# A change to a kernel

A Trainium2 kernel in Tile for eight cores. Each change is traced through the code before it is run; then its result is given, and at the end why.

## The inputs

From the reference program:

~~~python
kernel_name = 'mk_sandwich_d1_jaxref_r8_5c4851'
_drawn_inputs = setup_float32
def setup_float32(seed: int=0):
    np.random.seed(seed)
    _w = jnp.asarray
    def _L0_attn_setup():
        import jax, jax.numpy as jnp
        import numpy as np
        B, L, IN_DIM = (4, 256, 128)
        H, D = (16, 64)
        OUT_DIM = 128
        key = jax.random.key(0)
        k1, k2, k3 = jax.random.split(key, 3)
        inputs = jax.random.normal(k1, (B, L, IN_DIM), dtype=jnp.float32)
        W_qkv = jax.random.normal(k2, (IN_DIM, 3 * H * D), dtype=jnp.float32) * IN_DIM ** (-0.5)
        W_out = jax.random.normal(k3, (H * D, OUT_DIM), dtype=jnp.float32) * (H * D) ** (-0.5)
        return {'inputs': inputs, 'W_qkv': W_qkv, 'W_out': W_out}
    _L0_attn_in = _L0_attn_setup()
    def _L0_ffn_setup():
        import jax, jax.numpy as jnp
        import numpy as np
        D_MODEL = 128
        D_FF = 512
        N_EXPERTS = 8
        INIT_SCALE = 0.1
        def _trunc_normal(key, shape, std):
            return std * jax.random.truncated_normal(key, -2.0, 2.0, shape, dtype=jnp.float32)
        key = jax.random.key(0)
        ks = jax.random.split(key, 5)
        x = jax.random.normal(ks[0], (4, 128, D_MODEL), dtype=jnp.float32)
        router_W = _trunc_normal(ks[1], (D_MODEL, N_EXPERTS), INIT_SCALE / np.sqrt(D_MODEL))
        router_b = jnp.zeros((N_EXPERTS,), dtype=jnp.float32)
        W1 = _trunc_normal(ks[2], (N_EXPERTS, D_MODEL, D_FF), INIT_SCALE / np.sqrt(D_MODEL))
        b1 = jnp.zeros((N_EXPERTS, D_FF), dtype=jnp.float32)
        W2 = _trunc_normal(ks[3], (N_EXPERTS, D_FF, D_MODEL), INIT_SCALE / np.sqrt(D_FF))
        b2 = jnp.zeros((N_EXPERTS, D_MODEL), dtype=jnp.float32)
        return {'x': x, 'router_W': router_W, 'router_b': router_b, 'W1': W1, 'b1': b1, 'W2': W2, 'b2': b2}
    _L0_ffn_in = _L0_ffn_setup()
    _d = {'L0_attn_inputs': _L0_attn_in['inputs'], 'L0_attn_W_qkv': _L0_attn_in['W_qkv'], 'L0_attn_W_out': _L0_attn_in['W_out'], 'L0_ffn_router_W': _L0_ffn_in['router_W'], 'L0_ffn_router_b': _L0_ffn_in['router_b'], 'L0_ffn_W1': _L0_ffn_in['W1'], 'L0_ffn_b1': _L0_ffn_in['b1'], 'L0_ffn_W2': _L0_ffn_in['W2'], 'L0_ffn_b2': _L0_ffn_in['b2']}
    _x0 = _d['L0_attn_inputs']
    _d['L0_attn_inputs'] = jax.random.normal(jax.random.fold_in(jax.random.key(0), 1), (2, 1024, 128), dtype=_x0.dtype)
    del _x0
    return _d
def setup_float32(seed=0):
    import zlib
    import numpy as np
    out = dict(_drawn_inputs(seed))
    spreads = {'L0_ffn_router_b': (0.0, 0.1), 'L0_ffn_b1': (0.0, 0.1), 'L0_ffn_b2': (0.0, 0.1)}
    factors = {}
    for name, (base, spread) in spreads.items():
        noise = np.random.default_rng([zlib.crc32(name.encode()), seed]).standard_normal(out[name].shape)
        drawn = base * np.exp(spread * noise) if base else spread * noise
        out[name] = jnp.asarray(drawn.astype(out[name].dtype))
    for name, factor in factors.items():
        out[name] = (out[name] * factor).astype(out[name].dtype)
    return out
def setup_inputs():
    return {k: jnp.asarray(v).astype(jnp.bfloat16) for k, v in setup_float32(0).items()}
~~~

## The kernel

This version passes the check below.

~~~python
from contextlib import ExitStack
from concourse import mybir
import concourse.bass as bass
from concourse.masks import make_identity
F32 = mybir.dt.float32
F16 = mybir.dt.float16
BF = mybir.dt.bfloat16
U32 = mybir.dt.uint32
AF = mybir.ActivationFunctionType
ALU = mybir.AluOpType
GROUPS = [list(range(8))]
BANK = 2048
def input_shard_spec():
    return {"L0_attn_inputs": (None, ("core_a", "core_b", "hbm"), None)}
def kernel(tc, ins, outs):
    nc = tc.nc
    x = ins["L0_attn_inputs"]
    wqkv = ins["L0_attn_W_qkv"]
    wout = ins["L0_attn_W_out"]
    rw = ins["L0_ffn_router_W"]
    rb = ins["L0_ffn_router_b"]
    w1 = ins["L0_ffn_W1"]
    b1 = ins["L0_ffn_b1"]
    w2 = ins["L0_ffn_W2"]
    b2 = ins["L0_ffn_b2"]
    out = outs[0]
    with ExitStack() as es:
        cst = es.enter_context(tc.sbuf_pool(name="cst", bufs=1))
        wk = es.enter_context(tc.sbuf_pool(name="wk", bufs=2))
        pP = es.enter_context(tc.sbuf_pool(name="pP", bufs=7))
        ps = es.enter_context(tc.psum_pool(name="ps", bufs=1))
        turn = {"S": 0, "M": 0, "z": 0}
        places = {"S": (0, 2), "M": (6, 7), "z": (0, 1, 2), "O": (4,)}
        def psum(kind, shape, dtype, name):
            n = turn.get(kind, 0)
            turn[kind] = n + 1
            spots = places[kind]
            return ps.tile(shape, dtype, name=f"{name}_{n}", offset=BANK * spots[n % len(spots)])
        xs = cst.tile([128, 2, 128], BF, name="xs")
        nc.sync.dma_start(out=xs[:], in_=x[:, :, :].rearrange("b p d -> p b d"))
        nc.scalar.preload_act_table_set("natural_log_exp_and_others")
        wq = cst.tile([128, 3, 128], BF, name="wq")
        pid = nc.sync.partition_id()
        nc.sync.dma_start(
            out=wq[:],
            in_=wqkv[:, :].rearrange("d (t c) -> d t c", t=3)[:, :, bass.ds(pid * 128, 128)],
        )
        eps = cst.tile([128, 1], F32, name="eps")
        nc.vector.memset(eps[:], 1e-5)
        ident = cst.tile([128, 128], F16, name="ident")
        make_identity(nc, ident[:])
        identf = cst.tile([128, 128], F32, name="identf")
        make_identity(nc, identf[:])
        V = cst.tile([128, 16, 2, 65], F16, name="V")
        nc.gpsimd.memset(V[:, :, :, 64:65], 1.0)
        iota8 = cst.tile([128, 8], F32, name="iota8")
        nc.gpsimd.iota(iota8[:], pattern=[[1, 8]], base=0, channel_multiplier=0, allow_small_or_imprecise_dtypes=True)
        def rstd_of(var, tag):
            r = wk.tile([128, 1], F32, name="r" + tag)
            lnv = wk.tile([128, 1], F32, name="lnv" + tag)
            nc.scalar.activation(lnv[:], var, AF.Ln, bias=eps[:])
            nc.scalar.activation(r[:], lnv[:], AF.Exp, scale=-0.5)
            return r
        def stats(src, tag, pool=None):
            st = wk.tile([128, 6], F32, name="st" + tag)
            mv = (pool or wk).tile([128, 2], F32, name="mv" + tag)
            nc.vector.bn_stats(st[:], src)
            nc.vector.bn_aggr(mv[:], st[:])
            return mv
        XT = [cst.tile([128, 8, 128], F16, name=f"XT{b}") for b in range(2)]
        OT = [cst.tile([128, 8, 128], F16, name=f"OT{b}") for b in range(2)]
        ORx = [cst.tile([128, 8, 128], F16, name=f"OR{b}") for b in range(2)]
        OUTB = [cst.tile([128, 128], BF, name=f"OUTB{b}") for b in range(2)]
        OUTG = [cst.tile([128, 8, 128], BF, name=f"OUTG{b}") for b in range(2)]
        cc = es.enter_context(tc.collective(
            replica_groups=GROUPS,
            shared_outs=[t[:] for t in XT + ORx + OUTG], sems=6))
        def send(k, dst, src, **pat):
            inc = cc.remote_dma_broadcast_einops(dst[:], src[:], remote_sem=cc.sems[k], **pat)
            cc.wait_inc(cc.sems[k], inc, acquire=[dst[:]])
        mvx = []
        for b in range(2):
            mv = stats(xs[:, b, :], f"x{b}", cst)
            mvx.append(mv)
            r = rstd_of(mv[:, 1:2], "x")
            xn = wk.tile([128, 128], F16, name="xn")
            nc.vector.tensor_scalar(xn[:], xs[:, b, :], mv[:, 0:1], r[:], ALU.subtract, ALU.mult)
            pt = psum("M", [128, 128], F16, "pt")
            nc.tensor.transpose(pt[:], xn[:], ident[:])
            xnT = cst.tile([128, 128], F16, name=f"xnT{b}")
            nc.vector.tensor_copy(xnT[:], pt[:])
            send(b, XT[b], xnT, repeat="R p c -> S p R c")
        xf32 = []
        xc32 = []
        for b in range(2):
            t = cst.tile([128, 128], F32, name=f"xf32_{b}")
            nc.gpsimd.tensor_copy(t[:], xs[:, b, :])
            xf32.append(t)
            t = cst.tile([128, 128], F32, name=f"xc32_{b}")
            nc.gpsimd.tensor_scalar(t[:], xs[:, b, :], mvx[b][:, 0:1], None, ALU.subtract)
            xc32.append(t)
        wo = cst.tile([128, 8, 128], BF, name="wo")
        w1s = cst.tile([128, 8, 128, 4], BF, name="w1s")
        w2s = cst.tile([128, 8, 4, 128], BF, name="w2s")
        b1r = cst.tile([128, 128, 4], BF, name="b1r")
        b2r = cst.tile([128, 128], BF, name="b2r")
        sel = cst.tile([128, 8, 128], BF, name="sel")
        nc.gpsimd.memset(b1r[:], 0.0)
        nc.gpsimd.memset(b2r[:], 0.0)
        nc.gpsimd.memset(sel[:], 1.0)
        nc.gpsimd.affine_select(out=sel[:], in_=sel[:], pattern=[[-1, 8], [0, 128]], compare_op=ALU.is_equal, fill=0.0, base=0, channel_multiplier=1)
        b1c = cst.tile([128, 4, 8], F32, name="b1c")
        identb = cst.tile([8, 8], BF, name="identb")
        rwb = cst.tile([128, 8], BF, name="rwb")
        rwf = cst.tile([128, 8], F32, name="rwf")
        rbb = cst.tile([128, 8], BF, name="rbb")
        def load_weights():
            gate = cst.tile([1, 1], F16, name="gate")
            g = nc.sync.dma_start(out=gate[:], in_=XT[1][0:1, 0, 0:1])
            loads = [
                (wo[:], wout[:, :].rearrange("(r p) n -> p r n", p=128)),
                (rwb[:], rw[:, :]),
                (rbb[:], rb[:].unsqueeze(0).to_broadcast([128, 8])),
                (b1r[0:8, :, :], b1[:, :].rearrange("e (p c) -> e p c", c=4)),
                (b2r[0:8, :], b2[:, :]),
            ]
            for e in range(0, 8, 4):
                loads.append((w1s[:, e:e + 4, :, :], w1[e:e + 4, :, :].rearrange("e d (p c) -> d e p c", c=4)))
            for e in range(0, 8, 4):
                loads.append((w2s[:, e:e + 4, :, :], w2[e:e + 4, :, :].rearrange("e (p c) n -> p e c n", c=4)))
            with tc.issue_after(g.ins):
                for dst, src in loads:
                    nc.sync.dma_start(out=dst, in_=src)
            nc.vector.tensor_copy(rwf[:], rwb[:])
            nc.vector.tensor_copy(identb[:], ident[0:8, 0:8])
        def prep_b1():
            pb = psum("M", [128, 4, 8], BF, "pb")
            for c in range(4):
                nc.tensor.transpose(pb[:, c, :], b1r[0:8, :, c], identb[:])
            nc.vector.tensor_copy(b1c[:], pb[:])
        KT = [[cst.tile([128, 512], F16, name=f"KT{b}{c}") for c in range(2)] for b in range(2)]
        QT = [[cst.tile([128, 512], F16, name=f"QT{b}{c}") for c in range(2)] for b in range(2)]
        RC = cst.tile([128, 4, 2, 4], F32, name="RC")
        def proj(b, c, t):
            xc = XT[b][:, 4 * c:4 * c + 4, :].rearrange("p r c -> p (r c)")
            pm = psum("M", [128, 512], F32, "pm")
            nc.tensor.matmul(pm[:], lhsT=wq[:, t, :], rhs=xc, start=True, stop=True)
            nc.vector.tensor_copy((QT, KT)[t][b][c][:], pm[:])
        def proj_first():
            xc = XT[0][:, 0:4, :].rearrange("p r c -> p (r c)")
            parts = []
            for bank, t, lo, hi, eng in ((0, 0, 0, 256, 0), (1, 0, 256, 512, 1), (2, 1, 0, 128, 0), (3, 1, 128, 512, 1)):
                pm = ps.tile([128, 512], F32, name=f"pf{bank}", offset=BANK * bank)
                nc.tensor.matmul(pm[:, 0:hi - lo], lhsT=wq[:, t, :], rhs=xc[:, lo:hi], start=True, stop=True)
                dst = (QT, KT)[t][0][0][:, lo:hi]
                if eng:
                    nc.scalar.copy(dst, pm[:, 0:hi - lo])
                else:
                    nc.vector.tensor_copy(dst, pm[:, 0:hi - lo])
        def projv(b, c):
            pm = psum("M", [128, 4, 128], F32, "pm")
            for t in range(4):
                nc.tensor.matmul(pm[:, t, :], lhsT=XT[b][:, 4 * c + t, :], rhs=wq[:, 2, :], start=True, stop=True)
            blk = 8 * b + 4 * c
            nc.vector.tensor_copy(V[:, blk:blk + 4, :, 0:64], pm[:].rearrange("p t (h e) -> p t h e", h=2))
        steps = []
        for b in range(2):
            for c in range(2):
                js = list(range(4 * c + 4))
                packs = [[(j, 128 * max(0, j - 4 * c))] for j in js[:-2]] + [[(js[-2], 0), (js[-1], 256)]]
                if (b, c) == (1, 1):
                    packs = [packs[i] for i in (0, 4, 5, 6, 1, 2, 3)]
                for i, pk in enumerate(packs):
                    steps.append((b, c, pk, i == 0, i == len(packs) - 1))
        Pt = {}
        otile = {}
        def scores(k):
            b, c, pk, first, last = steps[k]
            s = psum("S", [128, 2, 512], F32, "s")
            for j, col in pk:
                n = 512 - 128 * max(0, j - 4 * c)
                for h in range(2):
                    nc.tensor.matmul(
                        s[:, h, col:col + n],
                        lhsT=KT[b][j // 4][64 * h:64 * h + 64, 128 * (j % 4):128 * (j % 4) + 128],
                        rhs=QT[b][c][64 * h:64 * h + 64, 512 - n:512],
                        start=True, stop=True)
            lo = pk[0][1]
            hi = pk[-1][1] + 512 - 128 * max(0, pk[-1][0] - 4 * c)
            P = pP.tile([128, 2, 512], F16, name="P", tag="P")
            nc.scalar.activation(P[:, :, lo:hi], s[:, :, lo:hi], AF.Exp, scale=0.125)
            for j, col in pk:
                if j >= 4 * c:
                    dg = P[:, :, col:col + 128]
                    nc.gpsimd.affine_select(out=dg, in_=dg, pattern=[[0, 2], [1, 128]], compare_op=ALU.is_ge, fill=0.0, base=0, channel_multiplier=-1)
            Pt[k] = P
        def values(k):
            b, c, pk, first, last = steps[k]
            if first:
                otile[b, c] = psum("O", [128, 2, 512], F32, "o")
            o = otile[b, c]
            P = Pt.pop(k)
            for j, col in pk:
                q0 = max(0, j - 4 * c)
                order = list(range(q0 + 1, 4)) + [q0] if j >= 4 * c else list(range(4))
                for h in range(2):
                    for i, qb in enumerate(order):
                        nc.tensor.matmul(
                            o[:, h, 65 * qb:65 * qb + 65],
                            lhsT=P[:, h, col + 128 * (qb - q0):col + 128 * (qb - q0) + 128],
                            rhs=V[:, 8 * b + j, h, :],
                            start=(j == 0 and i == 0), stop=(last and j == pk[-1][0]), skip_group_check=True)
        onorm = {}
        def normalise(b, c):
            o = otile[b, c]
            oo = o[:, :, 0:260].rearrange("p h (q e) -> p h q e", e=65)
            rc = RC[:, 2 * b + c, :, :]
            nc.vector.reciprocal(rc, oo[:, :, :, 64])
            on = wk.tile([128, 4, 2, 64], F16, name="on")
            for q in range(0, 4, 2):
                nc.vector.tensor_tensor(
                    on[:, q:q + 2, :, :].rearrange("p q h e -> p h q e"), oo[:, :, q:q + 2, 0:64],
                    rc[:, :, q:q + 2].unsqueeze(3).to_broadcast([128, 2, 2, 64]), ALU.mult)
            onorm[b, c] = on
        def flip(b, c):
            on = onorm.pop((b, c))
            pt = psum("M", [128, 4, 128], F16, "ptO")
            for q in range(4):
                nc.tensor.transpose(pt[:, q, :], on[:, q, :, :].rearrange("p h e -> p (h e)"), ident[:])
            nc.vector.tensor_copy(OT[b][:, 4 * c:4 * c + 4, :], pt[:])
        def exchange(b):
            send(2 + b, ORx[b], OT[b], rearrange="R p S c -> S p R c")
        F = {}
        def small(name):
            return wk.tile([128, 1], F32, name=name)
        def front1(b):
            a = psum("M", [128, 128], F32, "a")
            for r in range(8):
                nc.tensor.matmul(a[:], lhsT=ORx[b][:, r, :], rhs=wo[:, r, :], start=(r == 0), stop=(r == 7))
            mva = stats(a[:], "a")
            junk = wk.tile([128, 128], F32, name="junk")
            cov = small("cov")
            nc.vector.scalar_tensor_tensor(junk[:], a[:], 1.0 / 64, xc32[b][:], ALU.mult, ALU.mult, accum_out=cov[:])
            F[b] = dict(a=a, mva=mva, cov=cov, acc=None, h={}, y={})
        def front2(b):
            F[b]["ra"] = rstd_of(F[b]["mva"][:, 1:2], "a")
        def front3(b):
            f = F[b]
            tv = small("tv")
            nc.vector.tensor_scalar(tv[:], f["mva"][:, 1:2], f["ra"][:], f["cov"][:], ALU.mult, ALU.add)
            vu = small("vu")
            nc.vector.tensor_scalar(vu[:], tv[:], f["ra"][:], mvx[b][:, 1:2], ALU.mult, ALU.add)
            f["vu"] = vu
        def front4(b):
            F[b]["ru"] = rstd_of(F[b]["vu"][:], "u")
        def front5(b):
            f = F[b]
            u = wk.tile([128, 128], F32, name="u")
            nc.vector.scalar_tensor_tensor(u[:], f["a"][:], f["ra"][:], xf32[b][:], ALU.mult, ALU.add)
            mr = small("mr")
            nc.vector.tensor_tensor(mr[:], f["mva"][:, 0:1], f["ra"][:], ALU.mult)
            mu = small("mu")
            nc.vector.tensor_tensor(mu[:], mr[:], mvx[b][:, 0:1], ALU.add)
            x2 = wk.tile([128, 128], F32, name="x2")
            nc.gpsimd.tensor_scalar(x2[:], u[:], mr[:], None, ALU.subtract)
            f.update(u=u, mu=mu, x2=x2)
        def front6(b):
            f = F[b]
            xf = wk.tile([128, 128], F32, name="xf")
            nc.vector.tensor_scalar(xf[:], f["u"][:], f["mu"][:], f["ru"][:], ALU.subtract, ALU.mult)
            f["xf"] = xf
        def front7(b):
            f = F[b]
            pt = psum("M", [128, 128], F32, "ptx")
            nc.tensor.transpose(pt[:], f["xf"][:], identf[:])
            xT16 = wk.tile([128, 128], BF, name="xT16")
            nc.vector.tensor_copy(xT16[:], pt[:])
            xT32 = wk.tile([128, 128], F32, name="xT32")
            nc.vector.tensor_copy(xT32[:], pt[:])
            f.update(xT16=xT16, xT32=xT32)
        def router1(b):
            f = F[b]
            pl = psum("M", [128, 8], F32, "pl")
            nc.tensor.matmul(pl[:], lhsT=f["xT32"][:], rhs=rwf[:], start=True, stop=True)
            lg = wk.tile([128, 8], F32, name="lg")
            nc.vector.tensor_tensor(lg[:], pl[:], rbb[:], ALU.add)
            mx = wk.tile([128, 8], F32, name="mx")
            nc.vector.max(out=mx[:], in_=lg[:])
            nmx = small("nmx")
            nc.vector.tensor_scalar(nmx[:], mx[:, 0:1], -1.0, None, ALU.mult)
            ix = wk.tile([128, 8], U32, name="ix")
            nc.vector.max_index(ix[:], mx[:], lg[:])
            f.update(lg=lg, nmx=nmx, ix=ix)
        def router2(b):
            f = F[b]
            ex = wk.tile([128, 8], F32, name="ex")
            sm = small("sm")
            nc.scalar.activation(ex[:], f["lg"][:], AF.Exp, bias=f["nmx"][:], accum_out=sm[:])
            f["sm"] = sm
        def router3(b):
            f = F[b]
            ixf = small("ixf")
            nc.vector.tensor_copy(ixf[:], f["ix"][:, 0:1])
            g = small("g")
            nc.vector.reciprocal(g[:], f["sm"][:])
            gt = wk.tile([128, 8], F32, name="gt")
            nc.vector.tensor_scalar(gt[:], iota8[:], ixf[:], g[:], ALU.is_equal, ALU.mult)
            f["gt"] = gt
        ON_DVE = (1, 3)
        BY_CHUNK = (2, 5)
        def up_bias(b, e):
            f = F[b]
            z = psum("z", [128, 4, 128], F32, "z")
            if e not in BY_CHUNK:
                for c in range(4):
                    nc.tensor.matmul(z[:, c, :], lhsT=b1r[:, :, c], rhs=sel[:, e, :], start=(c == 0), stop=False, skip_group_check=True)
            f["h"][e] = z
        def up(b, e):
            f = F[b]
            if e not in f["h"]:
                up_bias(b, e)
            z = f["h"][e]
            for c in range(4):
                nc.tensor.matmul(z[:, c, :], lhsT=w1s[:, e, :, c], rhs=f["xT16"][:], start=(e in BY_CHUNK and c == 0), stop=(c == 3), skip_group_check=True)
        def relu(b, e):
            z = F[b]["h"][e]
            hT = wk.tile([128, 4, 128], BF, name="hT", tag="hT", bufs=6)
            if e in ON_DVE:
                nc.vector.tensor_scalar(hT[:], z[:], 0.0, None, ALU.max)
            elif e in BY_CHUNK:
                for c in range(4):
                    nc.scalar.activation(hT[:, c, :], z[:, c, :], AF.Relu, bias=b1c[:, c, e:e + 1])
            else:
                nc.scalar.activation(hT[:], z[:], AF.Relu)
            F[b]["h"][e] = hT
        def down(b, e):
            f = F[b]
            k = e // 3
            if e % 3 == 0:
                n = min(3, 8 - e)
                f["y"][k] = ps.tile([128, 3, 128], F32, name=f"y{b}{k}", offset=BANK * (3 + k))
                for i in range(n):
                    nc.tensor.matmul(f["y"][k][:, i, :], lhsT=sel[:, e + i, :], rhs=b2r[:], start=(i == 0), stop=False, skip_group_check=True)
            yv = f["y"][k][:, e % 3, :]
            hT = f["h"].pop(e)
            for c in range(4):
                nc.tensor.matmul(yv, lhsT=hT[:, c, :], rhs=w2s[:, e, c, :], start=False, stop=(c == 3), skip_group_check=True)
        def gather_y(b, e):
            f = F[b]
            gt = f["gt"]
            yv = f["y"][e // 3][:, e % 3, :]
            nacc = wk.tile([128, 128], F32, name="acc", tag="acc", bufs=2)
            if f["acc"] is None:
                nc.vector.tensor_scalar(nacc[:], yv, gt[:, e:e + 1], None, ALU.mult)
            else:
                nc.vector.scalar_tensor_tensor(nacc[:], yv, gt[:, e:e + 1], f["acc"][:], ALU.mult, ALU.add)
            f["acc"] = nacc
        def back1(b):
            F[b]["mvf"] = stats(F[b]["acc"][:], "f")
        def back2(b):
            F[b]["rf"] = rstd_of(F[b]["mvf"][:, 1:2], "f")
        def back3(b):
            f = F[b]
            t = wk.tile([128, 128], F32, name="t")
            nc.vector.tensor_scalar(t[:], f["acc"][:], f["mvf"][:, 0:1], f["rf"][:], ALU.subtract, ALU.mult)
            nc.vector.tensor_tensor(OUTB[b][:], t[:], f["x2"][:], ALU.add)
            send(4 + b, OUTG[b], OUTB[b], repeat="R p c -> S p R c")
            nc.sync.dma_start(out=out[b, :, :].rearrange("(r p) d -> p r d", p=128), in_=OUTG[b][:])
        load_weights()
        ET = mybir.EngineType
        es.enter_context(tc.manual_schedule(engines={ET.PE, ET.Activation, ET.DVE}))
        proj_first()
        extra = {
            0: [lambda: projv(0, 0), lambda: proj(0, 1, 0)],
            2: [lambda: proj(0, 1, 1)],
            4: [lambda: projv(0, 1)],
            5: [lambda: proj(1, 0, 1)],
            6: [lambda: proj(1, 0, 0)],
            8: [lambda: projv(1, 0)],
            9: [lambda: proj(1, 1, 1)],
            11: [lambda: proj(1, 1, 0)],
            12: [lambda: projv(1, 1)],
            14: [prep_b1],
            16: [lambda: front1(0)],
            17: [lambda: front2(0), lambda: front3(0)],
            18: [lambda: front4(0), lambda: front5(0), lambda: front6(0)],
        }
        nsteps = len(steps)
        pend = []
        waiting = []
        def retire(k):
            b, c, _, first, last = steps[k]
            values(k)
            if last:
                normalise(b, c)
                pend.append((k + (4 if c else 6), b, c))
        def flip_due(k):
            if pend and pend[0][0] <= k:
                _, b, c = pend.pop(0)
                flip(b, c)
                if c == 1:
                    exchange(b)
        for k in range(nsteps):
            scores(k)
            for fn in extra.get(k, ()):
                fn()
            waiting.append(k)
            n = 0
            while waiting and waiting[0] <= k - (4 if steps[waiting[0]][3] and waiting[0] else 2) and n < 2:
                retire(waiting.pop(0))
                n += 1
            flip_due(k)
        flip_due(18)
        retire(18)
        front7(0)
        retire(19)
        up(0, 0)
        relu(0, 0)
        up(0, 1)
        router1(0)
        router2(0)
        up(0, 2)
        flip_due(1000)
        relu(0, 1)
        relu(0, 2)
        router3(0)
        down(0, 0)
        up(0, 3)
        relu(0, 3)
        down(0, 1)
        up(0, 4)
        relu(0, 4)
        gather_y(0, 0)
        front1(1)
        down(0, 2)
        up(0, 5)
        front2(1)
        relu(0, 5)
        gather_y(0, 1)
        front3(1)
        down(0, 3)
        up(0, 6)
        front4(1)
        relu(0, 6)
        front5(1)
        gather_y(0, 2)
        down(0, 4)
        up(0, 7)
        relu(0, 7)
        gather_y(0, 3)
        front6(1)
        down(0, 5)
        up_bias(1, 0)
        gather_y(0, 4)
        front7(1)
        gather_y(0, 5)
        up(1, 0)
        relu(1, 0)
        down(0, 6)
        router1(1)
        up(1, 1)
        relu(1, 1)
        router2(1)
        up(1, 2)
        relu(1, 2)
        router3(1)
        down(0, 7)
        gather_y(0, 6)
        gather_y(0, 7)
        down(1, 0)
        up(1, 3)
        back1(0)
        relu(1, 3)
        down(1, 1)
        up(1, 4)
        back2(0)
        relu(1, 4)
        gather_y(1, 0)
        back3(0)
        down(1, 2)
        up(1, 5)
        relu(1, 5)
        gather_y(1, 1)
        gather_y(1, 2)
        down(1, 3)
        up(1, 6)
        relu(1, 6)
        down(1, 4)
        up(1, 7)
        relu(1, 7)
        down(1, 5)
        gather_y(1, 3)
        gather_y(1, 4)
        gather_y(1, 5)
        down(1, 6)
        down(1, 7)
        gather_y(1, 6)
        gather_y(1, 7)
        back1(1)
        back2(1)
        back3(1)
~~~

## The check

Each version is built for the chip and then run in the instruction-level simulator with its race detector on. The run must end, and the outputs must be finite and agree with the reference within bounds. A version can fail by a data race, a semaphore race, a deadlock, NaN or inf, wrong values, a read of memory that it has not written, or a refusal by the build. The simulator fills memory that was never written with NaN and refuses most reads of bytes that still belong to an earlier tile. Tile gives a tile its slot at its first write; tiles of one tag take their slots in the order in which the code first writes them, while other ready work may be reordered; a deadlock over slots is found when the kernel is built. The race detector takes semaphore waits and drains, with what follows from them, as order. Queue order serves between TensorE's matmuls and transposes, except in the row-tile case below; on another engine it does not order a compute instruction's write after an earlier compute instruction's read, whatever the distance. It also counts as data races, when nothing orders them, two engines on one PSUM bank and 32-partition quadrant, reads included; two matmuls from different row tiles of one tiling mode into one bank and quadrant; and two Pool instructions in which different Q7 cores both read or both write the same 16 partitions, the cores being counted from each operand's start partition. A wait on an engine's compute instruction covers its earlier compute instructions. Most reads of SBUF or PSUM bytes last written under another tensor's name are refused, padding included.

## Change 1, to the kernel above

~~~diff
--- before.py
+++ after.py
@@ -71,7 +71,7 @@
         OT = [cst.tile([128, 8, 128], F16, name=f"OT{b}") for b in range(2)]
         ORx = [cst.tile([128, 8, 128], F16, name=f"OR{b}") for b in range(2)]
         OUTB = [cst.tile([128, 128], BF, name=f"OUTB{b}") for b in range(2)]
-        OUTG = [cst.tile([128, 8, 128], BF, name=f"OUTG{b}") for b in range(2)]
+        OUTG = [cst.tile([64, 8, 2, 128], BF, name=f"OUTG{b}") for b in range(2)]
         cc = es.enter_context(tc.collective(
             replica_groups=GROUPS,
             shared_outs=[t[:] for t in XT + ORx + OUTG], sems=6))
@@ -307,7 +307,7 @@
             nc.vector.tensor_scalar(gt[:], iota8[:], ixf[:], g[:], ALU.is_equal, ALU.mult)
             f["gt"] = gt
         ON_DVE = (1, 3)
-        BY_CHUNK = (2, 5)
+        BY_CHUNK = (2, 4, 6)
         def up_bias(b, e):
             f = F[b]
             z = psum("z", [128, 4, 128], F32, "z")
@@ -335,20 +335,20 @@
             F[b]["h"][e] = hT
         def down(b, e):
             f = F[b]
-            k = e // 3
-            if e % 3 == 0:
-                n = min(3, 8 - e)
+            k = e % 3
+            if e < 3:
+                n = 3 if k < 2 else 2
                 f["y"][k] = ps.tile([128, 3, 128], F32, name=f"y{b}{k}", offset=BANK * (3 + k))
                 for i in range(n):
-                    nc.tensor.matmul(f["y"][k][:, i, :], lhsT=sel[:, e + i, :], rhs=b2r[:], start=(i == 0), stop=False, skip_group_check=True)
-            yv = f["y"][k][:, e % 3, :]
+                    nc.tensor.matmul(f["y"][k][:, i, :], lhsT=sel[:, e + 3 * i, :], rhs=b2r[:], start=(i == 0), stop=False, skip_group_check=True)
+            yv = f["y"][k][:, e // 3, :]
             hT = f["h"].pop(e)
             for c in range(4):
                 nc.tensor.matmul(yv, lhsT=hT[:, c, :], rhs=w2s[:, e, c, :], start=False, stop=(c == 3), skip_group_check=True)
         def gather_y(b, e):
             f = F[b]
             gt = f["gt"]
-            yv = f["y"][e // 3][:, e % 3, :]
+            yv = f["y"][e % 3][:, e // 3, :]
             nacc = wk.tile([128, 128], F32, name="acc", tag="acc", bufs=2)
             if f["acc"] is None:
                 nc.vector.tensor_scalar(nacc[:], yv, gt[:, e:e + 1], None, ALU.mult)
@@ -364,15 +364,15 @@
             t = wk.tile([128, 128], F32, name="t")
             nc.vector.tensor_scalar(t[:], f["acc"][:], f["mvf"][:, 0:1], f["rf"][:], ALU.subtract, ALU.mult)
             nc.vector.tensor_tensor(OUTB[b][:], t[:], f["x2"][:], ALU.add)
-            send(4 + b, OUTG[b], OUTB[b], repeat="R p c -> S p R c")
-            nc.sync.dma_start(out=out[b, :, :].rearrange("(r p) d -> p r d", p=128), in_=OUTG[b][:])
+            send(4 + b, OUTG[b], OUTB[b], repeat="R (q t) c -> S q R t c", sizes={"t": 2})
+            nc.sync.dma_start(out=out[b, :, :].rearrange("(r q t) d -> q r (t d)", q=64, t=2), in_=OUTG[b][:].rearrange("q r t d -> q r (t d)"))
         load_weights()
         ET = mybir.EngineType
         es.enter_context(tc.manual_schedule(engines={ET.PE, ET.Activation, ET.DVE}))
         proj_first()
         extra = {
-            0: [lambda: projv(0, 0), lambda: proj(0, 1, 0)],
-            2: [lambda: proj(0, 1, 1)],
+            1: [lambda: proj(0, 1, 0), lambda: projv(0, 0)],
+            3: [lambda: proj(0, 1, 1)],
             4: [lambda: projv(0, 1)],
             5: [lambda: proj(1, 0, 1)],
             6: [lambda: proj(1, 0, 0)],
@@ -429,12 +429,12 @@
         relu(0, 3)
         down(0, 1)
         up(0, 4)
-        relu(0, 4)
         gather_y(0, 0)
         front1(1)
+        relu(0, 4)
+        front2(1)
         down(0, 2)
         up(0, 5)
-        front2(1)
         relu(0, 5)
         gather_y(0, 1)
         front3(1)
@@ -449,52 +449,52 @@
         relu(0, 7)
         gather_y(0, 3)
         front6(1)
+        up_bias(1, 0)
         down(0, 5)
-        up_bias(1, 0)
+        front7(1)
         gather_y(0, 4)
-        front7(1)
         gather_y(0, 5)
         up(1, 0)
         relu(1, 0)
-        down(0, 6)
         router1(1)
         up(1, 1)
         relu(1, 1)
         router2(1)
+        down(0, 6)
         up(1, 2)
         relu(1, 2)
         router3(1)
         down(0, 7)
         gather_y(0, 6)
-        gather_y(0, 7)
         down(1, 0)
         up(1, 3)
-        back1(0)
+        gather_y(0, 7)
         relu(1, 3)
         down(1, 1)
+        back1(0)
         up(1, 4)
+        gather_y(1, 0)
         back2(0)
         relu(1, 4)
-        gather_y(1, 0)
+        gather_y(1, 1)
         back3(0)
         down(1, 2)
         up(1, 5)
         relu(1, 5)
-        gather_y(1, 1)
         gather_y(1, 2)
         down(1, 3)
         up(1, 6)
         relu(1, 6)
+        gather_y(1, 3)
         down(1, 4)
         up(1, 7)
         relu(1, 7)
+        gather_y(1, 4)
         down(1, 5)
-        gather_y(1, 3)
-        gather_y(1, 4)
         gather_y(1, 5)
         down(1, 6)
+        gather_y(1, 6)
         down(1, 7)
-        gather_y(1, 6)
         gather_y(1, 7)
         back1(1)
         back2(1)
~~~

### Trace

1. The diff, hunk by hunk.
 - `OUTG` becomes `[64, 8, 2, 128]` BF, still 4096 B per partition × 64 partitions against 2048 B × 128 before.
 - `BY_CHUNK` goes from (2, 5) to (2, 4, 6). It touches the z banks 0, 1, 2 and `b1c`.
 - `down`/`gather_y`: expert e now lives in y tile `e % 3`, slice `e // 3`. This touches banks 3, 4, 5 and `sel`, `b2r`.
 - `back3`: the send pattern splits the partition as `(q t)`, and the output DMA follows it. It touches semaphores 4 and 5.
 - `extra`: `proj(0,1,0)` and `projv(0,0)` move to step 1 and swap; `proj(0,1,1)` moves to step 3.
 - The tail: `relu(0,4)`, `front2(1)`, `up_bias(1,0)`, `front7(1)`, `down(0,6)`, `back1(0)` and many `gather_y` calls move. It touches tags `acc` (bufs=2) and `hT` (bufs=6), and the M, z and y banks.

2. `OUTG`. Growth is 2 × 2048 B per partition, 4 KiB in all. The `cst` weights take roughly 2 KiB (`wo`), 8 KiB (`w1s`) and 8 KiB (`w2s`), and the rest is of the same order, so the sum is far below the limit. Row p = 2q + t of rank r goes to `OUTG[q, r, t, :]`. The output view `"(r q t) d -> q r (t d)"` with q=64, t=2 gives row 128r + 2q + t. The two mappings agree.

3. Is the source side of that send legal? The Trainium skill's DMA page warns that an SBUF pattern whose later dim steps whole partitions is mis-addressed. If the library walked `OUTB` as q, t, c, then t would step a partition. The element order q, t, c equals p, c, so a plain `[128, 128]` source walk is also possible. How the call builds its descriptors is not printed. This remains a secondary risk.

4. `BY_CHUNK`. For e = 2, 4, 6 `up_bias` issues no bias matmul, and `up` uses `start=(e in BY_CHUNK and c == 0)`. That clears the bank's bits once, and chunks 1 to 3 then overwrite where bits are clear. `relu` adds `b1c[:, c, e:e + 1]` as the activation bias. Expert 5 now gets its bias matmul with `start=(c == 0)`, and its `up` accumulates. Each expert gets exactly one bias.

5. y layout. For e=0, k=0, n=3, the bias rows are `sel[:, 0 + 3i]`, experts 0, 3, 6. For k=1 they are 1, 4, 7; for k=2, n=2, they are 2 and 5. Slice `e // 3` gives 7 → y1 slice 2 and 5 → y2 slice 1. Only i=0 has start; the later slices find clear bits and overwrite. The arithmetic holds.

6. Do the y tiles find their banks free? y00 takes bank 3 after the last S tile (banks 2–3) was read by its Exp. y01 at `down(0,1)` and y02 at `down(0,2)` need banks 4 and 5 from the last O tile, read by `normalise(1,1)` in `retire(19)`, which is earlier. y10 at `down(1,0)` needs y00's readers 0, 3, 6 finished: `gather_y(0,6)` stands just before. y11 at `down(1,1)` needs 1, 4, 7: `gather_y(0,7)` stands before `relu(1,3)` and `down(1,1)`. y12 needs 2 and 5, gathered long before. Banks close.

7. `extra`. Extras run after `scores(k)`. `scores(3)` reads `QT[0][1]`, written in step 1. `KT[0][1]` is first read at j=4, step 7, and is written in step 3. `values(0)` is retired at k=2 and reads `V`, written by `projv(0,0)` at step 1. The M tiles keep their count and alternate 6, 7 with no flip before step 8. These moves are sound.

8. Tail, the M and z banks. `a` of b=1 lives from `front1(1)` to `front5(1)`, with no M tile allocated between them. `front7(1)` takes the other bank, and `router1(1)` returns to the bank of `a`, already read. `up_bias(1,0)` is z number 8, bank 2, whose earlier tenant, expert 5, was read by `relu(0,5)`. For `hT`, at `relu(1,2)` the live tiles are (0,7), (1,0), (1,1), (1,2), four of six.

9. Tail, tag `acc` with `bufs=2`. Every `gather_y` writes a new tile and reads the previous one. Number them: b=0 gives 0 to 7, then (1,0) is 8 and (1,1) is 9. `F[0]["acc"]` stays tile 7, read by `back1(0)` through `bn_stats` and by `back3(0)` through `nc.vector.tensor_scalar(t[:], f["acc"][:], ...)`.
 - Old order: `gather_y(1,0)`, `back3(0)`, ..., `gather_y(1,1)`. Tile 7 is finished before tile 9 is written.
 - New order: `back1(0)`, `up(1,4)`, `gather_y(1,0)`, `back2(0)`, `relu(1,4)`, `gather_y(1,1)`, `back3(0)`.

10. Is there a slot for tile 9? Tile 8 took the slot of tile 6, whose last reader is `gather_y(0,7)`. At `gather_y(1,1)`, tile 8 is its own input, `f["acc"][:]`, and cannot be released first. Tile 7 still has a reader in `back3(0)`. Both slots are held, so the write of tile 9 waits for the `tensor_scalar` of `back3(0)`.

11. Could the scheduler put `back3(0)` first? Both instructions are on VectorE, and `es.enter_context(tc.manual_schedule(engines={ET.PE, ET.Activation, ET.DVE}))` names DVE, so its instructions keep the code's order. `gather_y(1,1)` stands ahead of `back3(0)` in that order and waits for it. Nothing else releases tile 7, and the diff leaves `bufs=2` as it was. This is a cycle, independent of timing.

12. The remaining tail moves have no such cycle: `gather_y(1,2)` and later each need only the previous accumulator, and each follows its `down`.

13. Ranking: the cycle over the two `acc` slots is certain from the printed order and is expected when the build allocates slots. The split-partition send is only a possible fault, and a refusal there while the kernel is being traced is the main alternative. The forecast is a deadlock: `gather_y(1,1)` needs the slot that `back3(0)`, behind it on VectorE, still reads.

Verdict before the run: it deadlocks (chance of passing: 4 in 100).

### Result

The version deadlocked.

~~~text
concourse.bass_interp.DeadlockException: Deadlock detected!
Tile acc_946 (needed by I-947, InstTensorScalarPtr from kernel.py::356) is waiting for a slot of tag 'acc' (without tag= or offset=, a tile's tag is its name) of pool 'wk' (bufs=2); all of that tag's slots are held by acc_914, acc_935.
If the tiles on a line above must be live at the same time, raise bufs= for their tag or give some of them another tag.
Core 0, ins I-949, InstTensorScalarPtr from kernel.py::365 deadlocked waiting for instruction I-947, InstTensorScalarPtr from kernel.py::356 to start in instruction I-949
Core 0, ins I-950, InstTensorTensor from kernel.py::366 deadlocked waiting for instruction I-949, InstTensorScalarPtr from kernel.py::365 to complete in instruction I-950
Core 0, ins I-951, InstRemoteDMABroadcastHostgenTriggerAnt from kernel.py::79 deadlocked waiting for instruction I-950, InstTensorTensor from kernel.py::366 to complete in instruction I-951
Core 0, ins I-952, InstRemoteWaitInc from kernel.py::80 deadlocked waiting for instruction I-951, InstRemoteDMABroadcastHostgenTriggerAnt from kernel.py::79 to complete in instruction I-952
Core 0, ins I-953, InstDMACopy from kernel.py::368 deadlocked waiting for instruction I-952, InstRemoteWaitInc from kernel.py::80 to complete in instruction I-953
Core 0, ins I-953, InstDMACopy from kernel.py::368 deadlocked waiting for instruction I-951, InstRemoteDMABroadcastHostgenTriggerAnt from kernel.py::79 to complete in instruction I-953
Core 0, ins I-973, InstTensorScalarPtr from kernel.py::356 deadlocked waiting for instruction I-947, InstTensorScalarPtr from kernel.py::356 to complete in instruction I-973
Core 0, ins I-973, InstTensorScalarPtr from kernel.py::356 deadlocked waiting for instruction I-950, InstTensorTensor from kernel.py::366 to start in instruction I-973
[cut]
~~~

## Trying a fix

Steps 9 to 11 found this. `acc_946` is tile 9, `acc_914` and `acc_935` are tiles 7 and 8; I-947 is `gather_y(1, 1)`, and I-949, the `tensor_scalar` of `back3(0)`, waits for it to start. A third slot breaks the cycle and keeps the new order.

~~~diff
--- before.py
+++ after.py
@@ -350,5 +350,5 @@
             gt = f["gt"]
             yv = f["y"][e % 3][:, e // 3, :]
-            nacc = wk.tile([128, 128], F32, name="acc", tag="acc", bufs=2)
+            nacc = wk.tile([128, 128], F32, name="acc", tag="acc", bufs=3)
             if f["acc"] is None:
                 nc.vector.tensor_scalar(nacc[:], yv, gt[:, e:e + 1], None, ALU.mult)
~~~

Tiles 7, 8 and 9 then have a slot each. Tile 10, of `gather_y(1, 2)`, stands behind `back3(0)` and can take tile 7's slot, so three are enough. The cost is 512 bytes per partition, which is small here. The orders of the y, z and M banks close in the trace. The remaining risk is the split-partition send: it was built before the message but has not yet been run, so a wrong value there could still show. Chance of passing: 86 in 100.

The patched version passed the check.

The patch cures the fault: each accumulator finds a free slot, with no order added and no part of the change given up. It costs 512 bytes per partition. Moving `gather_y(1, 1)` behind `back3(0)` would also break the cycle, at the price of that move. The run covers the patched version as a whole, so the split-partition send and the other moves passed together and none alone; it was not run on a chip.

## Why change 1 failed

The message states the deciding rule: a new tile of a tag waits until one of that tag's slots is free. Both batches draw on the two slots of `acc`. Before the change `gather_y(1, 0)` also preceded `back3(0)`, but `gather_y(1, 1)` came after it, so batch 0's final sum had been read before batch 1 opened its second accumulator.

On a chip. The build stops while the instructions are being ordered, so no program exists and nothing reaches a chip.

The trace in hindsight. Step 10 decided it, with step 11 fixing the order on VectorE.

Step 9 is false in "Every `gather_y` writes a new tile and reads the previous one": the first of each batch finds `f["acc"]` equal to None and reads no accumulator, so `gather_y(1, 0)` does not read batch 0's sum. The count in step 10 does not rest on those words.

The doubt of step 3, the `(q t)` split in the send, is settled as far as the check goes: the patched version keeps that call and passed. The other moves of the diff passed with it too.

To carry over. When an instruction that opens a new tile of a tag is moved ahead of the last reader of an older tile, on an engine kept in code order, count the tiles of that tag live at that point, its own input included, against `bufs`.
